# A change to a kernel

A Trainium2 kernel in raw Bass. Each change is traced through the code before it is run; then its result is given, and at the end why.

## The inputs

From the reference program:

~~~python
kernel_name = 'mk_sandwich_d1_jaxref_r8_0cb057'
_drawn_inputs = setup_inputs
def setup_inputs(seed: int=0):
    np.random.seed(seed)
    _w = jnp.asarray
    def _L0_attn_setup():
        import jax, jax.numpy as jnp
        import numpy as np
        import math
        EMB = 256
        HEADS = 16
        HEAD_DIM = EMB // HEADS
        SCALE = math.sqrt(HEAD_DIM)
        def srms_norm(x, eps_min=1e-12):
            d = x.shape[-1]
            xf = x.astype(jnp.float32)
            norm = jnp.linalg.norm(xf * (1.0 / math.sqrt(d)), axis=-1, keepdims=True)
            norm = jnp.maximum(norm, eps_min)
            return (xf / norm).astype(x.dtype)
        key = jax.random.key(seed)
        ks = jax.random.split(key, 6)
        x = jax.random.normal(ks[0], (4, 512, EMB), dtype=jnp.float32)
        std = 1.0 / math.sqrt(EMB)
        Wq = jax.random.normal(ks[1], (EMB, EMB), dtype=jnp.float32) * std
        Wk = jax.random.normal(ks[2], (EMB, EMB), dtype=jnp.float32) * std
        Wv = jax.random.normal(ks[3], (EMB, EMB), dtype=jnp.float32) * std
        Wu = jax.random.normal(ks[4], (EMB, EMB), dtype=jnp.float32) * std
        Wo = jax.random.normal(ks[5], (EMB, EMB), dtype=jnp.float32) * std
        return {'x': x, 'Wq': Wq, 'Wk': Wk, 'Wv': Wv, 'Wu': Wu, 'Wo': Wo}
    _L0_attn_in = _L0_attn_setup()
    def _L0_ffn_setup():
        import jax, jax.numpy as jnp
        import numpy as np
        B, T = (1, 64)
        DIM = 256
        MOE_INTER = 176
        N_EXPERTS = 64
        TOPK = 6
        N_SHARED = 2
        SHARED_INTER = N_SHARED * MOE_INTER
        CAPACITY = 128
        ROUTE_SCALE = 1.0
        key = jax.random.key(seed)
        ks = jax.random.split(key, 8)
        def w(k, shape, fan_in):
            return jax.random.normal(k, shape, jnp.float32) * fan_in ** (-0.5)
        return {'x': jax.random.normal(ks[0], (B, T, DIM), jnp.float32), 'gate_w': w(ks[1], (N_EXPERTS, DIM), DIM), 'w1': w(ks[2], (N_EXPERTS, MOE_INTER, DIM), DIM), 'w2': w(ks[3], (N_EXPERTS, DIM, MOE_INTER), MOE_INTER), 'w3': w(ks[4], (N_EXPERTS, MOE_INTER, DIM), DIM), 'sw1': w(ks[5], (SHARED_INTER, DIM), DIM), 'sw2': w(ks[6], (DIM, SHARED_INTER), SHARED_INTER), 'sw3': w(ks[7], (SHARED_INTER, DIM), DIM)}
    _L0_ffn_in = _L0_ffn_setup()
    _d = {'L0_attn_x': _L0_attn_in['x'], 'L0_attn_Wq': _L0_attn_in['Wq'], 'L0_attn_Wk': _L0_attn_in['Wk'], 'L0_attn_Wv': _L0_attn_in['Wv'], 'L0_attn_Wu': _L0_attn_in['Wu'], 'L0_attn_Wo': _L0_attn_in['Wo'], 'L0_ffn_gate_w': _L0_ffn_in['gate_w'], 'L0_ffn_w1': _L0_ffn_in['w1'], 'L0_ffn_w2': _L0_ffn_in['w2'], 'L0_ffn_w3': _L0_ffn_in['w3'], 'L0_ffn_sw1': _L0_ffn_in['sw1'], 'L0_ffn_sw2': _L0_ffn_in['sw2'], 'L0_ffn_sw3': _L0_ffn_in['sw3']}
    _x0 = _d['L0_attn_x']
    _d['L0_attn_x'] = jax.random.normal(jax.random.fold_in(jax.random.key(seed), 1), (8, 512, 256), dtype=_x0.dtype)
    del _x0
    return _d
def setup_inputs(seed=0):
    import zlib
    import numpy as np
    out = dict(_drawn_inputs(seed))
    spreads = {}
    factors = {}
    for name, (base, spread) in spreads.items():
        noise = np.random.default_rng([zlib.crc32(name.encode()), seed]).standard_normal(out[name].shape)
        drawn = base * np.exp(spread * noise) if base else spread * noise
        out[name] = jnp.asarray(drawn.astype(out[name].dtype))
    for name, factor in factors.items():
        out[name] = (out[name] * factor).astype(out[name].dtype)
    return out
~~~

## The kernel

This version passes the check below. Parts that the changes do not touch are left out, as marked.

~~~python
from contextlib import ExitStack
import concourse.bass as bass
import numpy as np
from concourse import mybir
F32, F32R, F16, BF16 = mybir.dt.float32, mybir.dt.float32r, mybir.dt.float16, mybir.dt.bfloat16
I32, U32 = mybir.dt.int32, mybir.dt.uint32
ALU, ACT, AX = mybir.AluOpType, mybir.ActivationFunctionType, mybir.AxisListType
P = 128
B, L, D = 8, 512, 256
T = L // P
K = D // P
N = B * L
H, DH = 16, 16
E, F, CAP, TOPK = 64, 176, 128, 6
# ... lines 15 to 19 left out
HI, LO = 8, 16
GE = P // HI
G = E // GE
# ... lines 23 to 27 left out
EARLY = 2 * 2 * (K * 2 * F + 2 * D)
WORK = EARLY + 13312
def build(nc, x, wq, wk, wv, wu, wo, gate_w, w13, w2, sw13, sw2, out):
    ctx = ExitStack()
    with ctx:
        def sb(name, shape, dt=F32):
            return ctx.enter_context(nc.sbuf_tensor(name, shape, dt))
        def sem(name):
# ... lines 36 to 42 stand in the diff
        s13_hi, s13_lo = sb("s13_hi", [P, K, 2 * FS], F32R), sb("s13_lo", [P, K, 2 * FS], F32R)
        s2_hi, s2_lo = sb("s2_hi", [P, 3, D], F32R), sb("s2_lo", [P, 3, D], F32R)
# ... lines 45 to 51 left out
        ident = sb("ident", [P, P])
        block_mask = sb("block_mask", [P, P])
        before = sb("before", [P, P], BF16)
# ... lines 55 to 57 left out
        token_code = sb("token_code", [P, B, T])
        slot_dump = sb("slot_dump", [P, 1])
        own = sb("own", [P, GE])
        neg_half = sb("neg_half", [P, T * H])
# ... lines 62 to 68 stand in the diff
                self.tensor, self.at = tensor, 0
            def take(self, *shape):
                n = int(np.prod(shape))
                view = self.tensor[:, self.at:self.at + n]
                self.at += n
                names = "abcd"[:len(shape)]
                if len(shape) > 1:
                    view = view.rearrange(f"p ({' '.join(names)}) -> p {' '.join(names)}",
                                          **dict(zip(names[1:], shape[1:])))
                return view
        s = Carve(small)
        stats1, mv1, ve1, nm1, r1, shift1 = s.take(T, 6), s.take(T, 2), s.take(T), s.take(T), s.take(T), s.take(T)
        stats2, mv2, ve2, nm2, r2, shift2 = s.take(T, 6), s.take(T, 2), s.take(T), s.take(T), s.take(T), s.take(T)
# ... lines 82 to 87 stand in the diff
        taken_now = s.take(E)
        code = s.take(E)
        a = Carve(work)
        th, k_sb, v_sb, xn = (a.take(T, D) for _ in range(4))
# ... lines 92 to 115 stand in the diff
            w13_sb[room], w2_sb[room] = m.take(2, K, 2 * F), m.take(2, 2, D)
            assert room != 1 or m.at == EARLY
# ... lines 118 to 121 left out
        hidT = m.take(2, 2, P)
        ye = m.take(4, D)
# ... lines 124 to 143 stand in the diff
        S = {n: sem(n) for n in names}
        dma_x = [sem(f"dma_x{b}") for b in range(B)]
# ... lines 146 to 148 left out
        dma_s = [sem(f"dma_s{j}") for j in range(CS)]
        dma_out = [sem(f"dma_out{j}") for j in range(CS)]
        dma_xe = [sem(f"dma_xe{j}") for j in range(XS)]
        def wait_apart(engine, *waits):
            waits = [(S[n], v if isinstance(v, int) else engine.compute_val(v)) for n, v in waits]
            engine.wait_ge(S["pool_const"], 1)
# ... lines 155 to 160 left out
        def at(buffer, b):
            return buffer[:, b] if isinstance(b, int) else buffer[:, bass.ds(b, 1)].squeeze(1)
        def token_rows_of(tensor, b, width):
            first = 1 + b * L
            return tensor[bass.ds(first, L), 0:width].rearrange("(t p) d -> p t d", p=P)
# ... lines 166 to 171 left out
                body(i)
        def live(i, lag):
# ... lines 174 to 179 stand in the diff
            with engine.Fori(1, E // BODY - 1) as j:
                for k in range(BODY):
# ... lines 182 to 186 left out
        def _(sp):
            sp.dma_start(resid[:, 0], x[0].rearrange("(t p) d -> p t d", p=P)).then_inc(dma_x[0], 16)
# ... lines 189 to 205 left out
            def body(i):
                R, _ = live(i, 2)
                if isinstance(i, int) and i == B:
                    sp.wait_ge(S["dve_u"], 2 * B)
                    sp.wait_ge(S["pe_kv"], B)
                    sp.wait_ge(S["pe_trx"], 2 * B)
                    load_pair(0, 0)
                    load_pair(1, 1)
                if R:
# ... lines 215 to 217 left out
                    sp.dma_start(token_rows_of(rows, b, ROW), xg).then_inc(S["dma_rows"], 16)
                    sp.wait_ge(S["act_z"], 2 * b + 2)
# ... lines 220 to 232 stand in the diff
                for slot in range(WB):
                    sp.wait_ge(S["pe_edown"], (j - 1) * BODY + 2 * slot + 2)
                    load_pair(j * WB + slot, slot)
            sp.wait_ge(S["act_ye"], E)
# ... lines 237 to 255 stand in the diff
            pool.memset(zeros, 0.0).then_inc(S["pool_const"], 1)
# ... lines 257 to 279 left out
            def inverse_root(out_, in_, ready, value, done):
                pool.wait_ge(S[ready], value)
                pool.tensor_tensor(out_, in_, neg_half[:, 0:in_.shape[1]], ALU.pow).then_inc(S[done], 1)
            def norm_factors(r, shift, ve, nm, ready, root, done, value, used=None):
                if used is not None:
                    pool.wait_ge(S[used], value - 1)
                inverse_root(r, ve, ready, value, root)
                pool.wait_ge(S[root], value)
                pool.tensor_tensor(shift, nm, r, ALU.mult).then_inc(S[done], 1)
            norm_factors(r1, shift1, ve1, nm1, "dve_mv1", "pool_root1", "pool_r1", 1)
            def body(i):
                Nx, _ = live(i, -1)
# ... lines 292 to 303 stand in the diff
                                       norm.rearrange("p (n o) -> p n o", o=1).to_broadcast([P, T * H, DH]), ALU.mult).then_inc(S["pool_un"], 1)
# ... lines 305 to 311 left out
                if Q:
                    first = live(i, 1)[1]
                    norm_factors(r2, shift2, ve2, nm2, "dve_mv2", "pool_root2", "pool_r2", i, None if first else "act_yn")
                    pool.wait_ge(S["act_yn"], i)
                    x1 = at(resid, i - 1)
# ... lines 317 to 328 stand in the diff
                pool.indirect_dma_start(out=xe[:, k % XS, :], out_offset=None, in_=rows,
                                        in_offset=bass.IndirectOffsetOnAxis(ap=rows_now[:, k % XS:k % XS + 1], axis=0)).then_inc(dma_xe[k % XS], 16)
            def scatter(j, k, first):
# ... lines 332 to 334 left out
                pool.indirect_dma_start(out=sums[k % 2], out_offset=bass.IndirectOffsetOnAxis(ap=dest_now[:, k % 4:k % 4 + 1], axis=0),
                                        in_=ye[:, k % 4, :], in_offset=None, compute_op=ALU.add).then_inc(S[f"dma_scatter{k % 2}"], 16)
            for e in range(AHEAD):
                gather(0, e)
            def experts(j, k):
# ... lines 340 to 356 stand in the diff
                nc.scalar.activation(out_, in_, ACT.Copy).then_inc(S[done], 1)
            def weights_hi(n):
                act.wait_ge(dma_w[n], 16)
                hi_part(w_hi[:, :, n * D:(n + 1) * D], raw_w[:, :, n * D:(n + 1) * D], "act_w")
            def transposed_hi(out_, banks, ready, value, done):
                for c_ in range(K):
# ... lines 363 to 377 stand in the diff
            hi_part(s13_hi[:, :, :], raw_13, "act_w")
# ... lines 379 to 383 left out
            def body(i):
                Nx, _ = live(i, -1)
                Pr, Pfirst = live(i, 0)
                Q, Qfirst = live(i, 1)
                R, Rfirst = live(i, 2)
# ... lines 389 to 397 left out
                if Pr:
                    for c_ in range(K):
                        act.wait_ge(S["pe_q"], 2 * i + c_ + 1)
                        if not Pfirst:
                            act.wait_ge(S["pe_out"], 2 * i)
# ... lines 403 to 408 left out
                def keys_values(t):
                    act.wait_ge(S["pe_kvp"], 4 * i + t + 1)
                    if not Pfirst:
# ... lines 412 to 420 stand in the diff
                        act.wait_ge(S["pe_gate"], b)
# ... lines 422 to 446 left out
                def up_hi(j):
# ... lines 448 to 451 left out
                        act.wait_ge(S["pool_hT"], 3 * b)
# ... lines 453 to 462 stand in the diff
                    if not Qfirst:
                        act.wait_ge(S["pe_wo"], 2 * (i - 1))
                        act.wait_ge(S["dve_oT"], 2 * (i - 1))
# ... lines 466 to 507 left out
            def weigh(j, k, first):
                e = j * BODY + k
                act.wait_ge(S["pe_edown"], e + 1)
# ... lines 511 to 517 stand in the diff
                if not known or k + 1 < E:
# ... lines 519 to 521 left out
                if not known or 1 <= k <= E:
                    hidT_copy(j, k - 1, known and k < 3)
# ... lines 524 to 532 stand in the diff
            def tiles(ap, c_):
# ... lines 534 to 544 stand in the diff
                    self.base, self.n = base, 0
                def link(self, ins):
                    ins.then_inc(S["dve_link"], 1)
                    self.n += 1
                    dve.wait_ge(S["dve_link"], self.base + self.n)
                def link_apart(self, ins):
                    ins.then_inc(S["dve_link"], 1)
                    self.n += 1
# ... lines 553 to 571 stand in the diff
            base_links = c0.n
            def transposed_lo(out_, hi, banks, ready, value, sem_name):
                for c_ in range(K):
                    dve.wait_ge(S[ready], value + c_ + 1)
                    lo_part(out_[:, c_, :], bank[banks[c_]][:, :], hi[:, c_, :], sem_name)
            for n in range(4):
# ... lines 578 to 587 stand in the diff
                lo_part(s13_lo[:, :, :], raw_13, s13_hi[:, :, :], "dve_w")
                lo_part(s2_lo[:, 0:2, :], raw_2[:, 0:2, :], s2_hi[:, 0:2, :], "dve_w")
                lo_part(s2_lo[0:FS - 2 * P, 2, :], raw_2[0:FS - 2 * P, 2, :], s2_hi[0:FS - 2 * P, 2, :], "dve_w")
            def body(i):
                Nx, _ = live(i, -1)
                Pr, Pfirst = live(i, 0)
                Q, Qfirst = live(i, 1)
                R, Rfirst = live(i, 2)
                ch = Chain(links_before(i))
                b = i - 2
                def add_table(b_, banks):
                    for c_ in range(2):
                        dve.wait_ge(S["pe_table"], 2 * b_ + c_ + 1)
                        tb = table[:, 2 * c_:2 * c_ + 2].rearrange("p g l e -> p (g l e)")
                        nc.vector.tensor_tensor(tb, tb, bank[banks[c_]][:, :], ALU.add).then_inc(S["dve_table"], 1)
# ... lines 603 to 611 stand in the diff
                            dve.wait_ge(dma_x[b_], 16)
# ... lines 613 to 651 left out
                if Q:
                    dve.wait_ge(S["pool_un"], i)
                    dve.wait_ge(S["act_o"], 2 * i)
                    if not Qfirst:
                        dve.wait_ge(S["pe_tro"], 2 * (i - 1))
                    nc.vector.tensor_tensor(on, o_sb, un, ALU.mult).then_inc(S["dve_on"], 1)
                def onehots():
# ... lines 659 to 664 left out
                    code_b = at(token_code, b)
# ... lines 666 to 671 stand in the diff
                    dve.wait_ge(S["act_tu"], 3 * b + j + 1)
# ... lines 673 to 675 left out
                    ch.link(nc.vector.scalar_tensor_tensor(tu[0:w, j, :], tu[0:w, j, :], 1.0, bank[ba][0:w, :], ALU.add, ALU.mult))
                    nc.vector.scalar_tensor_tensor(hT[0:w, j, :], tu[0:w, j, :], 0.5, bank[bb][0:w, :], ALU.mult, ALU.mult).then_inc(S["dve_h"], 1)
                if R:
                    hidden(0)
                if R:
                    dve.wait_ge(S["pe_pos"], b + 1)
                    nc.vector.tensor_tensor(posi[:, :, :], bank[2][:, 0:T * E].rearrange("p (t e) -> p t e", t=T), penalty, ALU.add).then_inc(S["dve_pos"], 1)
                    hidden(1)
                if Q:
                    if not Qfirst:
                        dve.wait_ge(S["pe_wo"], 2 * (i - 1))
# ... lines 687 to 690 left out
                if R:
                    ch.link(nc.vector.tensor_reduce(taken_now, sel[:, :, :].rearrange("p t e -> p e t"), AX.X, ALU.add))
                    dve.wait_ge(S["dve_pos"], 2 * b + 1)
                    nc.vector.tensor_tensor(taken[:, :], taken[:, :], taken_now, ALU.add).then_inc(S["dve_pos"], 1)
# ... lines 695 to 697 left out
                    ch.link(nc.vector.tensor_copy(hi_h[:, :, :], hi_i[:, :, :]))
# ... lines 699 to 704 stand in the diff
                    norm_stats(y, stats2, mv2, ve2, nm2, ch, "dve_mv2", ("pe_wo", 2 * i), *([] if Qfirst else [("pool_r2", i - 1)]))
                if Pr:
                    dve.wait_ge(S["pe_kv"], i + 1)
                    if not Pfirst:
                        dve.wait_ge(S["pe_out"], 2 * i)
                    else:
                        dve.wait_ge(S["pool_const2"], 1)
                    nc.vector.tensor_tensor(kv_sb, bank[3][:, 0:K * P].rearrange("p (k n) -> p k n", k=K),
                                            block_mask[:, :].rearrange("p (o n) -> p o n", o=1).to_broadcast([P, K, P]), ALU.mult).then_inc(S["dve_kv"], 1)
                if R and Q:
                    onehots()
# ... lines 716 to 729 stand in the diff
            nc.vector.tensor_scalar(neg, cd, 0.0, float(N // 2), ALU.is_lt, ALU.add)
# ... lines 731 to 735 left out
            nc.vector.scalar_tensor_tensor(scatter_rows[:, :], used, slot_dump[:, 0:1], code, ALU.mult, ALU.add).then_inc(S["dve_index"], 1)
# ... lines 737 to 747 left out
            def hidden_rows(j, k, first):
                e = j * BODY + k
                dve.wait_ge(S["act_silu"], e + 1)
# ... lines 751 to 759 stand in the diff
                known = isinstance(j, int)
                if not known or k + AHEAD < E:
                    rows_list(j, k + AHEAD, known and k + AHEAD < XS)
                if not known or k < E:
# ... lines 764 to 779 stand in the diff
                for n, ((ah, al), (bh, bl)) in enumerate(pairs):
                    first, last_ = start and n == 0, stop and n == len(pairs) - 1
# ... lines 782 to 785 left out
            def transposes(src, banks, done):
                for c_ in range(K):
                    for t in range(T):
                        last = nc.tensor.transpose(bank[banks[c_]][:, tile_of(t)], src[:, t, c_ * P:(c_ + 1) * P], ident[:, :])
                    last.then_inc(S[done], 1)
# ... lines 791 to 797 left out
            def body(i):
                Nx, _ = live(i, -1)
                Pr, Pfirst = live(i, 0)
                Q, Qfirst = live(i, 1)
                R, Rfirst = live(i, 2)
# ... lines 803 to 885 left out
                if R:
                    if not Rfirst:
                        pe.wait_ge(S["act_z"], 2 * b)
                    up(0)
                    if Tb:
                        pe.wait_ge(S["dve_table"], 2 * (i - 2))
# ... lines 892 to 897 stand in the diff
                    if not Rfirst:
# ... lines 899 to 906 left out
                if Q:
                    pe.wait_ge(S["dve_on"], i)
                    if Pr:
                        pe.wait_ge(S["dve_u"], 2 * (i + 1))
                    else:
                        pe.wait_ge(S["act_o"], 2 * i)
# ... lines 913 to 918 stand in the diff
                if R:
                    pe.wait_ge(S["dve_h"], 3 * b + 1)
                    up(2)
                if Q:
                    pe.wait_ge(S["act_oT"], 2 * i)
                    pe.wait_ge(S["dve_oT"], 2 * i)
# ... lines 925 to 928 left out
                    for t in range(T):
                        last = product(bank[6 + t // 2][:, (t % 2) * D:(t % 2 + 1) * D],
# ... lines 931 to 949 stand in the diff
                    for t in range(T):
                        last = product(bank[4 + t // 2][:, (t % 2) * D:(t % 2 + 1) * D],
                                       [((hT_hi[0:w, j, tile_of(t)], hT_lo[0:w, j, tile_of(t)]), (s2_hi[0:w, j, :], s2_lo[0:w, j, :]))
                                        for j, (_, w) in enumerate(CHUNKS)])
# ... lines 954 to 961 stand in the diff
                if not first:
# ... lines 963 to 984 left out
            def expert_down(j, k, first):
# ... lines 986 to 990 left out
                    pe.wait_ge(S["act_ye"], e - 1)
# ... lines 992 to 998 stand in the diff
                if not known or k + 1 < E:
# ... lines 1000 to 1030 left out
~~~

## The check

Each version is built for the chip and then run in the instruction-level simulator with its race detector on. The run must end, and the outputs must be finite and agree with the reference within bounds. A version can fail by a data race, a semaphore race, a deadlock, NaN or inf, wrong values, a read of memory that it has not written, or a refusal by the build. The simulator fills memory that was never written with NaN and refuses most reads of bytes that still belong to an earlier tile.

## Change 1, to the kernel above

~~~diff
--- before.py
+++ after.py
@@ -36,7 +36,6 @@
             return ctx.enter_context(nc.semaphore(name))
         rows = nc.dram_tensor("token_rows", (1 + N, ROW), F32, kind="Internal").ap()
         sums = [nc.dram_tensor(f"sums{j}", (ACC_ROWS, D), F32, kind="Internal").ap() for j in range(2)]
-        slot_table = nc.dram_tensor("slot_table", (E, CAP), F32, kind="Internal").ap()
         resid = sb("resid", [P, B, T, D])
         WCOLS = 5 * D
         w_hi, w_lo = sb("w_hi", [P, K, WCOLS], F32R), sb("w_lo", [P, K, WCOLS], F32R)
@@ -62,7 +61,8 @@
         table = sb("table", [P, G, LO, GE])
         taken = sb("taken", [P, E], BF16)
         gather_rows, scatter_rows = sb("gather_rows", [P, E], U32), sb("scatter_rows", [P, E], U32)
-        small = sb("small", [P, 1036])
+        small = sb("small", [P, 1100])
+        root_bits = sb("root_bits", [P, T * H], I32)
         work = sb("work", [P, WORK])
         class Carve:
             def __init__(self, tensor):
@@ -82,6 +82,7 @@
         stats3, mv3, ve3, nm3, r3, shift3 = s.take(T, 6), s.take(T, 2), s.take(T), s.take(T), s.take(T), s.take(T)
         statsc, mvc, vec, nmc, rc, shiftc = s.take(T, 6), s.take(T, 2), s.take(2, T), s.take(2, T), s.take(2, T), s.take(2, T)
         power, norm = s.take(T * H), s.take(T * H)
+        root_work = s.take(T * H)
         top, expsum, expinv, top8 = s.take(T), s.take(T), s.take(T), s.take(T, 8)
         padded = s.take(T, E + 2)
         replaced = s.take(T, E + 2)
@@ -92,24 +93,26 @@
         a.take(EARLY - a.at)
         u_sb, o_sb, sq = (a.take(T, D) for _ in range(3))
         q_sb = a.take(K, L)
+        kv_sb = a.take(K, P)
+        raw_at = a.at
         on, y_sb, un = (a.take(T, D) for _ in range(3))
         x2T = y_sb.rearrange("p t d -> p (t d)").rearrange("p (k l) -> p k l", k=K)
+        slot_codes = sq[:, 1:3, :].rearrange("p t d -> p (t d)").rearrange("p (g h l) -> p g h l", g=G, h=HI)
+        logit, penalty = (a.take(T, E) for _ in range(2))
         xg = a.take(T, ROW)
         tu, hT = a.take(3, L), a.take(3, L)
         z_sb = a.take(T, D)
-        kv_sb = a.take(K, P)
-        logit, penalty = (a.take(T, E) for _ in range(2))
+        zeros = z_sb[:, 0, :]
         assert a.at <= WORK
         posi, lo_i, hi_i = (sb(n, [P, T, E], I32) for n in ("posi", "lo_i", "hi_i"))
         lo_h, hi_h = sb("lo_h", [P, T, E], F16), sb("hi_h", [P, T, E], F16)
         sel = sb("sel", [P, T, E], BF16)
         r = Carve(work)
-        r.at = EARLY + 4 * T * D
+        r.at = raw_at
         raw_w = r.take(K, WCOLS)
         raw_13 = r.take(K, 2 * FS)
         raw_2 = r.take(3, D)
-        zeros = r.take(D)
-        assert r.at <= WORK
+        assert r.at <= WORK - T * D
         m = Carve(work)
         w13_sb, w2_sb = [None] * WB, [None] * WB
         for room in range(WB):
@@ -124,20 +127,21 @@
         assert m.at <= WORK
         rows_now = sb("rows_now", [P, XS], U32)
         dest_now = sb("dest_now", [P, 4], U32)
-        CS = 3
+        CT = T // 2
+        CN, CS = B * T // CT, 6
         c = Carve(work)
-        s0, s1, total, fin = (c.take(CS, T, D) for _ in range(4))
+        s0, s1, total, fin = (c.take(CS, CT, D) for _ in range(4))
         assert c.at <= WORK
         bank = [ctx.enter_context(nc.psum_tensor(f"bank{j}", [P, 512], F32)) for j in range(8)]
-        names = """dma_wg dma_w13 dma_w2 dma_z dma_rows dma_table dma_table_back dma_zero_rows dma_zero0 dma_zero1
+        names = """dma_wg dma_w13 dma_w2 dma_z dma_rows dma_zero_rows dma_zero0 dma_zero1
             pool_const pool_const2 dve_const act_w dve_w
             dve_mv1 pool_r1 act_xn pe_trx act_xT dve_xT
             pe_q pe_kvp pe_u act_q act_kv act_th dve_u pe_kv dve_kv
-            pe_out act_o act_sq dve_power pool_norm pool_un dve_on pe_tro act_oT dve_oT pe_wo
+            pe_out act_o act_sq dve_power norm_ready pool_un dve_on pe_tro act_oT dve_oT pe_wo
             dve_mv2 pool_r2 act_yn pool_x1 pool_root1 pool_root2 pool_root3 pool_rootc dve_mv3 pool_r3 act_xn2 pe_trx2 act_x2T dve_x2T
             pe_gate dve_logit act_exp dve_scores dve_sel pe_pos dve_pos dve_onehot pe_table dve_table
             pe_up act_tu dve_h act_hT pool_hT pe_down act_z dve_link
-            pe_code dve_index
+            dve_slots pe_code dve_index
             pe_xeT act_xeT pe_eup act_silu dve_hid pe_hidT act_hidT pe_edown act_ye
             dma_scatter0 dma_scatter1
             dve_total dve_mvc pool_rc act_cn pool_fin dve_rows_now dve_dest_now""".split()
@@ -174,6 +178,8 @@
             if isinstance(i, int):
                 return 0 <= i - lag < B, i == lag
             return True, False
+        def short(i):
+            return isinstance(i, int) and i in (1, B)
         def expert_steps(engine, step, after=2):
             for k in range(BODY):
                 step(0, k)
@@ -220,13 +226,6 @@
                     sp.dma_start(token_rows_of(sums[0], b, D), z_sb).then_inc(S["dma_z"], 16)
             steps(sp, body)
             sp.wait_ge(S["dve_index"], 1)
-            for h in range(HI):
-                sp.dma_start(slot_table[:, h * LO:(h + 1) * LO].rearrange("(g e) l -> e g l", e=GE),
-                             sq[h * GE:(h + 1) * GE, 0, 0:G * LO].rearrange("p (g l) -> p g l", g=G)).then_inc(S["dma_table"], 16)
-            sp.wait_ge(S["dma_table"], 16 * HI)
-            sp.dma_start(sq[0:E, 1, 0:CAP], slot_table).then_inc(S["dma_table_back"], 16)
-            sp.wait_ge(S["dve_index"], 2)
-            sp.wait_ge(S["dma_z"], 16 * B)
             for pair in range(2, WB):
                 load_pair(pair, pair)
             with sp.Fori(1, E // BODY) as j:
@@ -237,19 +236,20 @@
             sp.wait_ge(S["pe_edown"], E)
             for j in range(2):
                 sp.wait_ge(S[f"dma_scatter{j}"], 16 * (E // 2))
-            def load_sums(b):
-                sp.dma_start(s0[:, b % CS], token_rows_of(sums[0], b, D)).then_inc(dma_s[b % CS], 16)
-                sp.dma_start(s1[:, b % CS], token_rows_of(sums[1], b, D)).then_inc(dma_s[b % CS], 16)
-            for b in range(CS):
-                load_sums(b)
-            for b in range(B):
-                if b + CS < B:
-                    sp.wait_ge(S["dve_total"], b + 1)
-                    load_sums(b + CS)
-                sp.wait_ge(S["pool_fin"], b + 1)
-                sp.dma_start(out[b].rearrange("(t p) d -> p t d", p=P), fin[:, b % CS]).then_inc(dma_out[b % CS], 16)
+            def load_sums(n):
+                for buffer, sum_ in ((s0, sums[0]), (s1, sums[1])):
+                    sp.dma_start(buffer[:, n % CS], sum_[1 + n * CT * P:1 + (n + 1) * CT * P, :].rearrange("(t p) d -> p t d", p=P)).then_inc(dma_s[n % CS], 16)
+            for n in range(CS):
+                load_sums(n)
+            for n in range(CN):
+                if n + CS < CN:
+                    sp.wait_ge(S["dve_total"], n + 1)
+                    load_sums(n + CS)
+                sp.wait_ge(S["pool_fin"], n + 1)
+                first = n % (T // CT) * CT * P
+                sp.dma_start(out[n * CT // T, first:first + CT * P].rearrange("(t p) d -> p t d", p=P), fin[:, n % CS]).then_inc(dma_out[n % CS], 16)
             for room in range(CS):
-                sp.wait_ge(dma_out[room], 16 * len(range(room, B, CS)))
+                sp.wait_ge(dma_out[room], 16 * len(range(room, CN, CS)))
             sp.wait_ge(S["dma_zero0"], 16)
         @block.gpsimd
         def _(pool):
@@ -292,12 +292,13 @@
                 Q, _ = live(i, 1)
                 R, _ = live(i, 2)
                 if Q:
-                    inverse_root(norm, power, "dve_power", i, "pool_norm")
+                    if not short(i):
+                        inverse_root(norm, power, "dve_power", i, "norm_ready")
                 if Nx:
                     norm_factors(r1, shift1, ve1, nm1, "dve_mv1", "pool_root1", "pool_r1", i + 2, "act_xn")
                 if Q:
                     pool.wait_ge(S["dve_u"], 2 * i)
-                    pool.wait_ge(S["pool_norm"], i)
+                    pool.wait_ge(S["norm_ready"], i)
                     if not live(i, 1)[1]:
                         pool.wait_ge(S["dve_on"], i - 1)
                     pool.tensor_tensor(un.rearrange("p t (h d) -> p (t h) d", d=DH), u_sb.rearrange("p t (h d) -> p (t h) d", d=DH),
@@ -317,12 +318,9 @@
                     pool.tensor_tensor(x1, x1, y_sb, ALU.add).then_inc(S["pool_x1"], 1)
                     norm_factors(r3, shift3, ve3, nm3, "dve_mv3", "pool_root3", "pool_r3", i, None if first else "act_xn2")
             steps(pool, body)
-            pool.wait_ge(S["dve_index"], 2)
+            pool.wait_ge(S["dve_index"], 1)
             pool.wait_ge(S["dma_rows"], 16 * B)
             pool.wait_ge(S["dma_zero_rows"], 16)
-            pool.wait_ge(S["dma_zero0"], 16)
-            pool.wait_ge(S["dma_zero1"], 16)
-            pool.wait_ge(S["dma_z"], 16 * B)
             def gather(j, k):
                 e = j * BODY + k
                 wait_apart(pool, ("dve_rows_now", e + 1))
@@ -340,17 +338,27 @@
                 known = isinstance(j, int)
                 if not known or k + AHEAD < E:
                     gather(j, k + AHEAD)
+                if known and k == 2:
+                    pool.wait_ge(S["dma_zero0"], 16)
+                    pool.wait_ge(S["dma_zero1"], 16)
+                    pool.wait_ge(S["dma_z"], 16 * B)
                 if not known or k >= 2:
                     scatter(j, k - 2, known and k < 4)
             expert_steps(pool, experts)
-            for b in range(B):
-                if b >= 2:
-                    pool.wait_ge(S["act_cn"], b - 1)
-                norm_factors(rc[:, b % 2], shiftc[:, b % 2], vec[:, b % 2], nmc[:, b % 2], "dve_mvc", "pool_rootc", "pool_rc", b + 1)
-                pool.wait_ge(S["act_cn"], b + 1)
-                if b >= CS:
-                    pool.wait_ge(dma_out[b % CS], 16 * (b // CS))
-                pool.tensor_tensor(fin[:, b % CS], resid[:, b], total[:, b % CS], ALU.add).then_inc(S["pool_fin"], 1)
+            def factors(n):
+                r_ = n % 2
+                if n >= 2:
+                    pool.wait_ge(S["act_cn"], n - 1)
+                norm_factors(rc[:, r_, 0:CT], shiftc[:, r_, 0:CT], vec[:, r_, 0:CT], nmc[:, r_, 0:CT], "dve_mvc", "pool_rootc", "pool_rc", n + 1)
+            factors(0)
+            for n in range(CN):
+                if n + 1 < CN:
+                    factors(n + 1)
+                pool.wait_ge(S["act_cn"], n + 1)
+                if n >= CS:
+                    pool.wait_ge(dma_out[n % CS], 16 * (n // CS))
+                first = n * CT % T
+                pool.tensor_tensor(fin[:, n % CS], resid[:, n * CT // T, first:first + CT], total[:, n % CS], ALU.add).then_inc(S["pool_fin"], 1)
         @block.scalar
         def _(act):
             def hi_part(out_, in_, done):
@@ -363,15 +371,16 @@
                     act.wait_ge(S[ready], value + c_ + 1)
                     hi_part(out_[:, c_, :], bank[banks[c_]][:, :], done)
             def normed(out_, rows_, r, shift, done):
-                for t in range(T):
+                for t in range(len(rows_)):
                     last = nc.scalar.activation(out_[:, t, 0:D], rows_[t], ACT.Identity, bias=shift[:, t:t + 1], scale=r[:, t:t + 1])
                 last.then_inc(S[done], 1)
             def tiles_of(x_):
-                return [x_[:, t, :] for t in range(T)]
+                return [x_[:, t, :] for t in range(x_.shape[1])]
+            for n in range(3):
+                weights_hi(n)
             act.wait_ge(S["pool_r1"], 1)
             normed(xn, tiles_of(resid[:, 0]), r1, shift1, "act_xn")
-            for n in range(4):
-                weights_hi(n)
+            weights_hi(3)
             transposed_hi(xT_hi, (2, 3), "pe_trx", 0, "act_xT")
             weights_hi(4)
             act.wait_ge(S["dma_w13"], 16)
@@ -412,9 +421,15 @@
                         act.wait_ge(S["pe_kv"], i)
                     nc.scalar.activation(k_sb[:, t, :], bank[t % 2][:, 0:D], ACT.Relu, scale=0.25)
                     nc.scalar.activation(v_sb[:, t, :], bank[t % 2][:, D:2 * D], ACT.Copy).then_inc(S["act_kv"], 1)
+                def next_rows():
+                    act.wait_ge(S["pool_r1"], i + 2)
+                    act.wait_ge(S["pe_trx"], 2 * (i + 1))
+                    normed(xn, tiles_of(at(resid, i + 1)), r1, shift1, "act_xn")
                 if Pr:
                     keys_values(0)
                     keys_values(1)
+                if Nx and Pfirst:
+                    next_rows()
                 if R:
                     if not Rfirst:
                         act.wait_ge(S["pe_up"], 3 * b)
@@ -453,10 +468,8 @@
                     hi_part(hT_hi[0:w, j, :], hT[0:w, j, :], "act_hT")
                 if R:
                     up_tanh(0)
-                if Nx:
-                    act.wait_ge(S["pool_r1"], i + 2)
-                    act.wait_ge(S["pe_trx"], 2 * (i + 1))
-                    normed(xn, tiles_of(at(resid, i + 1)), r1, shift1, "act_xn")
+                if Nx and not Pfirst:
+                    next_rows()
                 if R:
                     up_tanh(1)
                 if Q:
@@ -511,7 +524,7 @@
                 if not first:
                     act.wait_ge(S[f"dma_scatter{k % 2}"], 16 * (share(j, k, 2) - 1))
                 nc.scalar.activation(ye[:, k % 4], bank[6 + k % 2][:, 0:D], ACT.Copy, scale=xe[:, k % XS, bass.ds(D + e, 1)]).then_inc(S["act_ye"], 1)
-            act.wait_ge(S["dve_index"], 2)
+            act.wait_ge(S["dve_index"], 1)
             xeT_copy(0, 0, True)
             def experts(j, k):
                 known = isinstance(j, int)
@@ -524,9 +537,9 @@
                 if not known or k >= 2:
                     weigh(j, k - 2, known and k < 6)
             expert_steps(act, experts)
-            for b in range(B):
-                act.wait_ge(S["pool_rc"], b + 1)
-                normed(total[:, b % CS], tiles_of(total[:, b % CS]), rc[:, b % 2], shiftc[:, b % 2], "act_cn")
+            for n in range(CN):
+                act.wait_ge(S["pool_rc"], n + 1)
+                normed(total[:, n % CS], tiles_of(total[:, n % CS]), rc[:, n % 2], shiftc[:, n % 2], "act_cn")
         @block.vector
         def _(dve):
             done = {"n": 0}
@@ -534,11 +547,6 @@
                 return ap[:, 2 * c_:2 * c_ + 2, :].rearrange("p t d -> p (t d)")
             def lo_part(out_, in_, hi, sem_name):
                 nc.vector.tensor_tensor(out_, in_, hi.bitcast(F32), ALU.subtract).then_inc(S[sem_name], 1)
-            dve.wait_ge(S["pool_const"], 2)
-            nc.vector.scalar_tensor_tensor(token_code[:, :, :].rearrange("p b t -> p (b t)"), token_code[:, :, :].rearrange("p b t -> p (b t)"), 0.0,
-                                           token_code[:, :, :].rearrange("p b t -> p (b t)"), ALU.is_ge, ALU.add).then_inc(S["dve_const"], 1)
-            dve.wait_ge(S["dve_const"], 1)
-            LINKS = {"A": 0}
             class Chain:
                 per = 0
                 def __init__(self, base):
@@ -553,19 +561,23 @@
                     wait_apart(dve, ("dve_link", self.base + self.n))
             def norm_stats(rows_, stats, mv, ve, nm, chain, mv_done, *ready):
                 wait_apart(dve, *ready)
-                for t in range(T):
+                for t in range(len(rows_)):
                     last = nc.vector.bn_stats(stats[:, t, :], rows_[t])
                 chain.link_apart(last)
-                for t in range(T):
+                for t in range(len(rows_)):
                     last = nc.vector.bn_aggr(mv[:, t, :], stats[:, t, :])
                 chain.link(last)
                 nc.vector.tensor_scalar(ve, mv[:, :, 1], EPS, None, ALU.add)
                 nc.vector.tensor_scalar(nm, mv[:, :, 0], -1.0, None, ALU.mult).then_inc(S[mv_done], 1)
             c0 = Chain(0)
+            dve.wait_ge(dma_x[0], 16)
+            norm_stats([resid[:, 0, t, :] for t in range(T)], stats1, mv1, ve1, nm1, c0, "dve_mv1")
+            dve.wait_ge(S["pool_const"], 2)
+            nc.vector.scalar_tensor_tensor(token_code[:, :, :].rearrange("p b t -> p (b t)"), token_code[:, :, :].rearrange("p b t -> p (b t)"), 0.0,
+                                           token_code[:, :, :].rearrange("p b t -> p (b t)"), ALU.is_ge, ALU.add).then_inc(S["dve_const"], 1)
+            dve.wait_ge(S["dve_const"], 1)
             dve.wait_ge(S["pool_const"], 3)
             nc.vector.tensor_reduce(own[:, :], ident[:, :].rearrange("p (h e) -> p e h", e=GE), AX.X, ALU.add)
-            dve.wait_ge(dma_x[0], 16)
-            norm_stats([resid[:, 0, t, :] for t in range(T)], stats1, mv1, ve1, nm1, c0, "dve_mv1")
             def weights_lo(n):
                 dve.wait_ge(S["act_w"], n + 1)
                 lo_part(w_lo[:, :, n * D:(n + 1) * D], raw_w[:, :, n * D:(n + 1) * D], w_hi[:, :, n * D:(n + 1) * D], "dve_w")
@@ -578,10 +590,22 @@
                 weights_lo(n)
             transposed_lo(xT_lo, xT_hi, (2, 3), "act_xT", 0, "dve_xT")
             PER_N, PER_Q, PER_R = 2, 5, 14
+            ROOT, SLOTS = 11 - 1, 2
             def links_before(i):
                 if not isinstance(i, int):
-                    return base_links + PER_N * i + PER_Q * (i - 1) + PER_R * (i - 2)
-                return base_links + sum(PER_N * live(j, -1)[0] + PER_Q * live(j, 1)[0] + PER_R * live(j, 2)[0] for j in range(i))
+                    return base_links + PER_N * i + PER_Q * (i - 1) + PER_R * (i - 2) + ROOT
+                return base_links + sum(PER_N * live(j, -1)[0] + PER_Q * live(j, 1)[0] + PER_R * live(j, 2)[0] + ROOT * short(j) for j in range(i))
+            def inverse_root(out_, in_, chain, done):
+                y, w = out_, root_work
+                chain.link(nc.vector.tensor_scalar(root_bits[:, :], in_.bitcast(I32), 1, None, ALU.logical_shift_right))
+                chain.link(nc.vector.tensor_scalar(y.bitcast(I32), root_bits[:, :], -1.0, float(0x5F375A00), ALU.mult, ALU.add))
+                for round_ in range(3):
+                    chain.link(nc.vector.scalar_tensor_tensor(w, in_, -0.5, y, ALU.mult, ALU.mult))
+                    chain.link(nc.vector.tensor_tensor(w, w, y, ALU.mult))
+                    last = nc.vector.scalar_tensor_tensor(y, w, 1.5, y, ALU.add, ALU.mult)
+                    if round_ < 2:
+                        chain.link(last)
+                last.then_inc(S[done], 1)
             def late_weights():
                 weights_lo(4)
                 dve.wait_ge(S["act_w"], 8)
@@ -603,9 +627,14 @@
                 if Q:
                     dve.wait_ge(S["act_sq"], 2 * i)
                     if not Qfirst:
-                        dve.wait_ge(S["pool_norm"], i - 1)
+                        dve.wait_ge(S["norm_ready"], i - 1)
                     ch.link(nc.vector.tensor_reduce(power, sq.rearrange("p t (h d) -> p (t h) d", d=DH), AX.X, ALU.add))
                     nc.vector.tensor_scalar(power, power, 4.0 / DH, 4.0 * EPS_NORM ** 2, ALU.mult, ALU.max).then_inc(S["dve_power"], 1)
+                    if short(i):
+                        dve.wait_ge(S["dve_power"], i)
+                        if i > 1:
+                            dve.wait_ge(S["pool_un"], i - 1)
+                        inverse_root(norm, power, ch, "norm_ready")
                 if Nx:
                     if isinstance(i, int):
                         for b_ in range(i + 1, B if i == PEEL - 1 else i + 2):
@@ -666,6 +695,15 @@
                     for t in range(T):
                         last = nc.vector.tensor_scalar(onehot_hi[:, t], onehot_hi[:, t], code_b[:, t:t + 1], None, ALU.mult)
                     last.then_inc(S["dve_onehot"], 1)
+                def slot_operands():
+                    dve.wait_ge(S["dve_table"], 2 * B)
+                    masked = o_sb.rearrange("p t d -> p (t d)").rearrange("p (n e) -> p n e", e=GE)
+                    ch.link(nc.vector.tensor_tensor(masked, table[:, :, :, :].rearrange("p g l e -> p (g l) e"),
+                                                    own[:, :].rearrange("p (o e) -> p o e", o=1).to_broadcast([P, G * LO, GE]), ALU.mult))
+                    own_codes = sq[:, 0, 0:G * LO]
+                    ch.link(nc.vector.tensor_reduce(own_codes, masked, AX.X, ALU.add))
+                    nc.vector.tensor_tensor(slot_codes, own_codes.rearrange("p (g o l) -> p g o l", g=G, o=1).to_broadcast([P, G, HI, LO]),
+                                            block_mask[:, :].rearrange("p (o h l) -> p o h l", o=1, l=LO).to_broadcast([P, G, HI, LO]), ALU.mult).then_inc(S["dve_slots"], 1)
                 def hidden(j):
                     w = CHUNKS[j][1]
                     ba, bb = ((4, 5), (6, 7), (4, 5))[j]
@@ -699,6 +737,7 @@
                     if not Q:
                         onehots()
                         add_table(b, (0, 1))
+                        slot_operands()
                     hidden(2)
                 if Q:
                     y = [bank[6 + t // 2][:, (t % 2) * D:(t % 2 + 1) * D] for t in range(T)]
@@ -716,14 +755,9 @@
                 if Q:
                     x1 = at(resid, i - 1)
                     norm_stats([x1[:, t, :] for t in range(T)], stats3, mv3, ve3, nm3, ch, "dve_mv3", ("pool_x1", i), *([] if Qfirst else [("pool_r3", i - 1)]))
-                assert ch.n == PER_N * Nx + PER_Q * Q + PER_R * R
+                assert ch.n == PER_N * Nx + PER_Q * Q + PER_R * R + ROOT * short(i) + SLOTS * (R and not Q)
             steps(dve, body)
-            tail = Chain(links_before(B + 2))
-            dve.wait_ge(S["dve_table"], 2 * B)
-            masked = o_sb.rearrange("p t d -> p (t d)").rearrange("p (n e) -> p n e", e=GE)
-            tail.link(nc.vector.tensor_tensor(masked, table[:, :, :, :].rearrange("p g l e -> p (g l) e"),
-                                              own[:, :].rearrange("p (o e) -> p o e", o=1).to_broadcast([P, G * LO, GE]), ALU.mult))
-            nc.vector.tensor_reduce(sq[:, 0, 0:G * LO], masked, AX.X, ALU.add).then_inc(S["dve_index"], 1)
+            tail = Chain(links_before(B + 2) + SLOTS)
             dve.wait_ge(S["pe_code"], 1)
             cd = bank[0][:, 0:E]
             neg, used = logit[:, 0, :], logit[:, 1, :]
@@ -751,9 +785,8 @@
                 if not first:
                     dve.wait_ge(S["pe_hidT"], e - 1)
                 nc.vector.tensor_tensor(hid[:, k % 2], silu_a[:, k % 2], bank[2 + k % 2][:, F:2 * F], ALU.mult).then_inc(S["dve_hid"], 1)
-            for n in ("dma_z", "dma_rows"):
-                dve.wait_ge(S[n], 16 * B)
-            dve.wait_ge(S["dve_index"], 2)
+            dve.wait_ge(S["dma_rows"], 16 * B)
+            dve.wait_ge(S["dve_index"], 1)
             for e in range(AHEAD):
                 rows_list(0, e, True)
             def experts(j, k):
@@ -764,16 +797,15 @@
                     dest_list(j, k, known and k < 4)
                 hidden_rows(j, k, known and k < 2)
             expert_steps(dve, experts, after=0)
-            def sum_and_stats(b):
-                room = b % CS
-                dve.wait_ge(dma_s[room], 32 * (b // CS + 1))
-                if b >= CS:
-                    dve.wait_ge(S["pool_fin"], b - CS + 1)
+            for n in range(CN):
+                room, r_ = n % CS, n % 2
+                dve.wait_ge(dma_s[room], 32 * (n // CS + 1))
+                if n >= CS:
+                    dve.wait_ge(S["pool_fin"], n - CS + 1)
                 nc.vector.tensor_tensor(total[:, room], s0[:, room], s1[:, room], ALU.add).then_inc(S["dve_total"], 1)
-                used = [("pool_rc", b - 1)] if b >= 2 else []
-                norm_stats([total[:, room, t, :] for t in range(T)], statsc, mvc, vec[:, b % 2], nmc[:, b % 2], tail, "dve_mvc", ("dve_total", b + 1), *used)
-            for b in range(B):
-                sum_and_stats(b)
+                used = [("pool_rc", n - 1)] if n >= 2 else []
+                norm_stats([total[:, room, t, :] for t in range(CT)], statsc, mvc[:, 0:CT], vec[:, r_, 0:CT], nmc[:, r_, 0:CT], tail, "dve_mvc",
+                           ("dve_total", n + 1), *used)
         @block.tensor
         def _(pe):
             def product(out_, pairs, start=True, stop=True):
@@ -892,6 +924,15 @@
                     else:
                         pe.wait_ge(S["act_yn"], i - 1)
                     up(1)
+                def blocks_kv():
+                    pe.wait_ge(S["act_kv"], 4 * i + 4)
+                    for c_ in range(K):
+                        for t in range(T):
+                            last = nc.tensor.matmul(bank[3][:, c_ * P:(c_ + 1) * P], k_sb[:, t, c_ * P:(c_ + 1) * P], v_sb[:, t, c_ * P:(c_ + 1) * P],
+                                                    start=(t == 0), stop=(t == T - 1))
+                    last.then_inc(S["pe_kv"], 1)
+                if Pfirst:
+                    blocks_kv()
                 if R:
                     pe.wait_ge(S["dve_logit"], b + 1)
                     pe.wait_ge(S["dve_sel"], b + 1)
@@ -913,6 +954,8 @@
                     transposes(on, (0, 1), "pe_tro")
                 if Nx:
                     pe.wait_ge(S["act_xn"], i + 2)
+                    if Pfirst:
+                        pe.wait_ge(S["dve_kv"], 1)
                     if R:
                         pe.wait_ge(S["dve_pos"], 2 * b + 1)
                     transposes(xn, (2, 3), "pe_trx")
@@ -931,19 +974,18 @@
                                        [(parts(oT_hi, oT_lo, ALL, k, tile_of(t)), parts(w_hi, w_lo, ALL, k, slice(4 * D, 5 * D))) for k in range(K)])
                         if t % 2:
                             last.then_inc(S["pe_wo"], 1)
-                if Pr:
+                if Pr and not Pfirst:
                     if Nx:
                         pe.wait_ge(S["act_xT"], 2 * i + 4)
                         pe.wait_ge(S["dve_xT"], 2 * i + 4)
-                    pe.wait_ge(S["act_kv"], 4 * i + 4)
-                    for c_ in range(K):
-                        for t in range(T):
-                            last = nc.tensor.matmul(bank[3][:, c_ * P:(c_ + 1) * P], k_sb[:, t, c_ * P:(c_ + 1) * P], v_sb[:, t, c_ * P:(c_ + 1) * P],
-                                                    start=(t == 0), stop=(t == T - 1))
-                    last.then_inc(S["pe_kv"], 1)
+                    blocks_kv()
                 if R:
                     if not Q:
                         queue_table(b, (0, 1))
+                        pe.wait_ge(S["dve_slots"], 1)
+                        for g in range(G):
+                            last = nc.tensor.matmul(bank[0][:, g * GE:(g + 1) * GE], slot_codes[:, g].rearrange("p h l -> p (h l)"), own[:, :], start=True, stop=True)
+                        last.then_inc(S["pe_code"], 1)
                     pe.wait_ge(S["dve_h"], 3 * b + 3)
                     pe.wait_ge(S["act_hT"], 3 * b + 3)
                     pe.wait_ge(S["pool_hT"], 3 * b + 3)
@@ -954,8 +996,6 @@
                         if t % 2:
                             last.then_inc(S["pe_down"], 1)
             steps(pe, body)
-            pe.wait_ge(S["dma_table_back"], 16)
-            nc.tensor.transpose(bank[0][:, 0:E], sq[0:E, 1, 0:CAP], ident[0:E, 0:E]).then_inc(S["pe_code"], 1)
             def tokens_T(j, k, first):
                 e = j * BODY + k
                 pe.wait_ge(dma_xe[k % XS], 16 * (share(j, k, XS) + 1))
@@ -992,7 +1032,8 @@
                 for c_ in range(2):
                     last = nc.tensor.matmul(bank[6 + k % 2][:, 0:D], hidT[0:FH, k % 2, c_, :], w2_sb[slot][0:FH, k % 2, c_, :], start=(c_ == 0), stop=(c_ == 1))
                 last.then_inc(S["pe_edown"], 1)
-            pe.wait_ge(S["dve_index"], 2)
+            pe.wait_ge(S["dve_index"], 1)
+            pe.wait_ge(S["act_z"], 2 * B)
             tokens_T(0, 0, True)
             def experts(j, k):
                 known = isinstance(j, int)
~~~

### Trace

1. The hunks in order.
- The DRAM `slot_table` goes. `small` grows by 64 words, and `root_bits` [128,64] I32 and `root_work` are new.
- The carve of `work` moves: `kv_sb` after `q_sb`, `logit`/`penalty` before `xg`, `zeros` aliased to `z_sb[:, 0, :]`, raw weights from `raw_at`.
- The closing stage works on half batches: CT=2, CN=16, CS=6.
- Semaphores: `dma_table*` go, `pool_norm` becomes `norm_ready`, and `dve_slots` is new.
- SP loses the table round trip and a `dma_z` wait. Pool skips its root when `short(i)`, delays the zero and `dma_z` waits to k==2, and runs `factors` one ahead.
- ACT reorders startup and runs `next_rows` earlier at i=0.
- DVE reorders startup, gains `inverse_root` and `slot_operands`, and loses its tail reduction.
- PE gains `blocks_kv` early for `Pfirst`, a `dve_kv` wait before the xn transposes, slot matmuls into bank 0, and an `act_z` wait.

2. Carve, in words. EARLY = 4·(704+512) = 4864. u, o, sq and q fill 4864–8960, kv 8960–9216, on/y/un 9216–12288, and logit/penalty end at 12800. If ROW is 320 (its line is left out), xg ends at 14080, tu/hT at 17152, and z at 18176 = WORK. Raw weights run 9216–13952, under the assert's 17152. `kv_sb` no longer shares words with raw weights, which suits an earlier kv at i=0. The waits that guard `zeros` before the first `z_sb` write are not printed.

3. Do the removed `dma_z` waits expose `z_sb`? Two expert rooms hold 4864 words. BODY = 2·WB must divide 64, and WB=8 would overrun WORK, so at most four rooms reach 9728. The `xe` lines are left out. The visible pieces, with up to 8 `xe` rows of 320, stay well below 17152. Scatter still waits on `dma_z` at k==2, ahead of its first issue. No collision shows.

4. The root on DVE. Links: 2, plus 3·2, plus 2 = 10 = ROOT. The constant 0x5F375A00 has nine low zero bits, so it fits fp32's 24 significant bits. Three Newton rounds take a few percent of error below fp32 noise. The shift is on I32 in and out, so it is a raw-bit operation.

   `norm_ready` has two incrementing engines. DVE raises it to 1, and Pool waits for 1 before it raises it to 2. At i=8 DVE waits for 7 before its own increment. The increments are therefore chained. `norm` itself is guarded by `pool_un` at i=8.

5. The slot codes. With HI=8, LO=16, GE=16, G=4, `slot_codes` is 512 words = `sq[:, 1:3]`. The mask keeps h==h', and `own` selects e', so bank 0 row (h',l), column g·16+e' receives the code of that expert and slot. This is what the transpose gave.

   DVE waits for `dve_table` 16 before the operands, so bank 0 has been read before PE overwrites it. On PE the wait on `dve_slots` follows `queue_table`. DVE reaches `slot_operands` after `add_table` and before `hidden(2)`, so no cycle arises here. `dve_index` now has one increment, and every printed wait asks for 1.

6. The closing stage. `factors(n+1)` waits for `dve_mvc` n+2. DVE's trip n+1 waits for `pool_fin` n+1−6+1 = n−4, and Pool has already issued n of them. `dma_s` counts 32 per room use, and `dma_out` at n=6 wants 16. The last trip, n=15, writes `out[7, 256:512]`. The shapes [P,2] agree throughout.

7. Trip i=0 on PE. `Pr`, `Pfirst` and `Nx` hold; Q and R do not. The order is now `blocks_kv()`, with wait `act_kv` 4 and then `pe_kv`=1. The xn transposes follow, after `pe.wait_ge(S["act_xn"], i + 2)` and the new `pe.wait_ge(S["dve_kv"], 1)`, and raise `pe_trx` from 2 to 4. On ACT `next_rows` waits for `pool_r1` 2 and `pe_trx` 2, both reachable. The new wait protects bank 3: DVE must read kv there before the transposes overwrite it.

8. Question: can DVE reach `dve_kv`=1 before those transposes? The kv product stands late in DVE's body, under `if Pr:` with `dve.wait_ge(S["pe_kv"], i + 1)`. Only `onehots`, the Q-only `stats3` and the assert follow it. Where, then, does DVE produce the low part of the next xT? That call is in a left-out line, but the passing version fixes its place.

   In it, PE at i=0 waited `pe.wait_ge(S["dve_xT"], 2 * i + 4)`, that is 4, before issuing the kv matmuls that raise `pe_kv`. The initial `transposed_lo(xT_lo, ...)` gives 2 (K=2). The other two must come from DVE's body at i=0, through `lo_part` on `nc.vector`. Had they stood after the kv product, DVE would have waited for `pe_kv` while PE waited for `dve_xT`, and that version would have hung. They therefore precede the kv product, and no hunk moves either one.

9. The new version with that order. PE stops at `dve_kv` ≥ 1 and has not raised `pe_trx` past 2. ACT's next `transposed_hi` for xT needs `pe_trx` 3, so `act_xT` stays at 2. DVE reaches its `transposed_lo` for the next x, which waits for `act_xT` 3, and cannot go on to the kv product that raises `dve_kv`. The cycle is PE → DVE → ACT → PE.

   Could one queue step past its blocked wait? The Trainium skill describes each engine as its own instruction stream synchronized through semaphores, with the VectorE queue strict FIFO. The only reordering it gives PE is LDWEIGHTS moving ahead. No other printed line raises `dve_kv`. The cycle stands on every schedule, in the first trip.

10. Could an earlier fault come first? Startup on DVE runs `norm_stats` after `dma_x[0]`, then the constants, and the number of links in `c0` is unchanged. ACT's `weights_hi(0..2)` before xn need only weight DMAs. `zeros` is not reused before i=2. Nothing printed fails sooner.

11. Weighing. The slot matmuls, the DVE root and the half-batch ending hold as printed. The wait on `dve_kv` before the first trip's xn transposes closes a cycle with DVE's fixed order of xT before kv. The place of a left-out call is an inference, and the passing version forces it. The forecast is a deadlock in trip i=0.

Verdict before the run: it deadlocks (chance of passing: 6 in 100).

### Result

The version deadlocked.

~~~text
DeadlockException: Deadlock detected!
simulate(): machine quiescent with 31 timeline(s) still parked — deadlock:
  core 0 I-1015: parked on SemWait { wait: SyncWait { sync_type: semaphore, id: 116, ant_name: Some("pe_trx"), wait_mode: sem_ge_imm, wait_value: Some(3), wait_reg: None }, receive_overhead_ns: 8 }
  core 0 I-2053: parked on SemWait { wait: SyncWait { sync_type: semaphore, id: 117, ant_name: Some("act_xT"), wait_mode: sem_ge_imm, wait_value: Some(3), wait_reg: None }, receive_overhead_ns: 7 }
  core 0 I-335: parked on SemWait { wait: SyncWait { sync_type: semaphore, id: 113, ant_name: Some("dve_mv1"), wait_mode: sem_ge_imm, wait_value: Some(3), wait_reg: None }, receive_overhead_ns: 35 }
[cut]
~~~

## Why change 1 failed

Another version passed the same check. Against the failing version:

~~~diff
--- before.py
+++ after.py
@@ -715,6 +715,16 @@
                     nc.vector.scalar_tensor_tensor(hT[0:w, j, :], tu[0:w, j, :], 0.5, bank[bb][0:w, :], ALU.mult, ALU.mult).then_inc(S["dve_h"], 1)
                 if R:
                     hidden(0)
+                def own_blocks():
+                    dve.wait_ge(S["pe_kv"], i + 1)
+                    if not Pfirst:
+                        dve.wait_ge(S["pe_out"], 2 * i)
+                    else:
+                        dve.wait_ge(S["pool_const2"], 1)
+                    nc.vector.tensor_tensor(kv_sb, bank[3][:, 0:K * P].rearrange("p (k n) -> p k n", k=K),
+                                            block_mask[:, :].rearrange("p (o n) -> p o n", o=1).to_broadcast([P, K, P]), ALU.mult).then_inc(S["dve_kv"], 1)
+                if Pfirst:
+                    own_blocks()
                 if R:
                     dve.wait_ge(S["pe_pos"], b + 1)
                     nc.vector.tensor_tensor(posi[:, :, :], bank[2][:, 0:T * E].rearrange("p (t e) -> p t e", t=T), penalty, ALU.add).then_inc(S["dve_pos"], 1)
@@ -742,14 +752,8 @@
                 if Q:
                     y = [bank[6 + t // 2][:, (t % 2) * D:(t % 2 + 1) * D] for t in range(T)]
                     norm_stats(y, stats2, mv2, ve2, nm2, ch, "dve_mv2", ("pe_wo", 2 * i), *([] if Qfirst else [("pool_r2", i - 1)]))
-                if Pr:
-                    dve.wait_ge(S["pe_kv"], i + 1)
-                    if not Pfirst:
-                        dve.wait_ge(S["pe_out"], 2 * i)
-                    else:
-                        dve.wait_ge(S["pool_const2"], 1)
-                    nc.vector.tensor_tensor(kv_sb, bank[3][:, 0:K * P].rearrange("p (k n) -> p k n", k=K),
-                                            block_mask[:, :].rearrange("p (o n) -> p o n", o=1).to_broadcast([P, K, P]), ALU.mult).then_inc(S["dve_kv"], 1)
+                if Pr and not Pfirst:
+                    own_blocks()
                 if R and Q:
                     onehots()
                 if Q:
~~~

At i=0 the change puts `pe.wait_ge(S["dve_kv"], 1)` before `transposes(xn, (2, 3), "pe_trx")`. The startup transposes leave `pe_trx` at 2. `dve_kv` is raised only by the masked product into `kv_sb`, which in the failing version stands late in DVE's body. Before it, in DVE's order, comes the low part of the next xT; that call is not printed, but the passing version's `pe.wait_ge(S["dve_xT"], 2 * i + 4)` before the kv matmuls forces the place. That low part needs `act_xT` 3, ACT's copy needs `pe_trx` 3, and PE holds those transposes until `dve_kv`.

The message shows two links: I-1015 parked on `pe_trx` 3 and I-2053 on `act_xT` 3. PE's own wait on `dve_kv` lies in the cut part or is not shown. I-335, on `dve_mv1` 3, is likely a follower.

The repair moves the product into `own_blocks` and calls it under `if Pfirst:` right after `hidden(0)`, ahead of that low part; the other trips keep the late call. This cures the cycle and keeps the wait that guards bank 3. The rule is in the code, with in-order engine queues from the Trainium skill. A chip would hang too, since the semaphores form the cycle; not run there.

The trace in hindsight. Steps 8 and 9 decided it: the old `dve_xT` 4 wait fixes DVE's order, and the new wait closes PE to DVE to ACT to PE. The values 3 for `pe_trx` and `act_xT` are those in the message. Step 8 rested on a left-out call, inferred rather than seen; the result and the moved product bear it out. Step 2 assumed ROW, and step 3 rested on unseen `xe` lines. Step 5's "no cycle arises here", the DVE root and the half-batch ending were not reached by the failing run; the repaired version passes with those lines untouched by the hunks shown. One clause of step 2 is false: `kv_sb` did not share words with the raw weights before the change either. With ROW 320 it lay at 17408–17664, while the raw weights and `zeros` ended at 13952; the forecast did not rest on that clause.

To carry over. When a wait is added on one engine so that a bank can be reused earlier, find the instruction that raises the semaphore and check everything queued before it on its own engine for a need of what the new wait now holds back.
